# A change to a kernel

A Trainium2 kernel in raw Bass. Each change is traced through the code before it is run; then its result is given, and at the end why.

## The inputs

The reference program's inputs, by name, type and shape:

~~~text
L0_attn_x: float32 [4, 1024, 256]
L0_attn_W_kvd: float32 [256, 64]
L0_attn_b_kvd: float32 [64]
L0_attn_W_ku: float32 [64, 2048]
L0_attn_b_ku: float32 [2048]
L0_attn_W_vu: float32 [64, 2048]
L0_attn_b_vu: float32 [2048]
L0_attn_W_kr: float32 [64, 1024]
L0_attn_b_kr: float32 [1024]
L0_attn_W_qd: float32 [256, 192]
L0_attn_b_qd: float32 [192]
L0_attn_W_qu: float32 [192, 2048]
L0_attn_b_qu: float32 [2048]
L0_attn_W_qr: float32 [192, 1024]
L0_attn_b_qr: float32 [1024]
L0_attn_W_o: float32 [2048, 256]
L0_attn_b_o: float32 [256]
L0_ffn_weight: float32 [256, 256]
L0_ffn_bias: float32 [256]
~~~

## The kernel

This version passes the check below. Parts that the changes do not touch are left out, as marked.

~~~python
from contextlib import ExitStack
import numpy as np
import concourse.bass as bass
from concourse import mybir
F32 = mybir.dt.float32
F32R = mybir.dt.float32r
BF16 = mybir.dt.bfloat16
ACT = mybir.ActivationFunctionType
ALU = mybir.AluOpType
AX = mybir.AxisListType
ds = bass.ds
P = 128
NB, SEQ, HID = 4, 1024, 256
NH, HD, RD = 16, 128, 64
KVC, QC = 64, 192
NT = SEQ // P
HALF = SEQ // 2
PAIRS = NH // 2
SCALE = float(np.float32(1.0 / np.sqrt(HD + RD)))
EPS = 1e-5
MASKED = 1.0e30
LONG_SHORT = tuple((NT - 1 - n, n) for n in range(NT // 2))
BLOCKS = len(LONG_SHORT)
SCORE_ITEMS = 4
DRAIN = 3
GROUPS = 5
KEY_CHUNKS = {qt: [(c, max(256, min(HALF, (qt + 1) * P - c))) for c in range(0, (qt + 1) * P, HALF)] for qt in range(NT)}
KEY_CHUNKS[4] = [(0, 384), (384, 256)]
KEY_COLUMN = {qt: P if qt == 4 else 0 for qt in range(NT)}
assert all((long + 2) // 2 + (short + 2) // 2 == GROUPS for long, short in LONG_SHORT)
ROPE_K, QUERY_X, QUERY_Y = range(3)
PROJ_ITEMS = 3
ROPE_OPS, HI_OPS = 10, 4
LN_PIECES = 4
LN_TILES = NT // LN_PIECES
COMBINE_STEPS, REFINE_STEPS = 4, 5
PROLOGUE = (("transpose", 0, 0), ("transpose", 0, 1), ("down", 0, 0), ("down", 0, 1), ("project", 0, ROPE_K), ("project", 0, QUERY_X),
            ("project", 0, QUERY_Y), ("bias", 0, 0), ("linear", 0, 0), ("linear", 0, 1), ("natural", 0, 0), ("natural", 0, 1))
STEPS = NB * PAIRS
NEXT_PAIR = {(0, 0): (ROPE_K,), (0, 3): (QUERY_X,), (1, 1): (QUERY_Y,)}
NEXT_BATCH = {(5, 3, 0): (("transpose", 0),), (5, 3, 3): (("transpose", 1),), (6, 0, 3): (("down", 0),), (6, 1, 2): (("down", 1),),
              (6, 2, 2): (("linear", 0),), (6, 3, 2): (("linear", 1),), (7, 3, 0): (("natural", 0),), (7, 3, 2): (("natural", 1),)}
def ring_entries():
    entries = list(PROLOGUE)
    for g in range(STEPS * BLOCKS):
        m, n = divmod(g, BLOCKS)
        b, pair = divmod(m, PAIRS)
        for x in range(SCORE_ITEMS):
            if b + 1 < NB:
                entries += [(what, b + 1, k) for what, k in NEXT_BATCH.get((pair, n, x), ())]
            if m + 1 < STEPS:
                entries += [("project", m + 1, k) for k in NEXT_PAIR.get((n, x), ())]
            entries.append(("score", g, x))
    return entries
ENTRIES = ring_entries()
ITEM = {entry: i for i, entry in enumerate(ENTRIES)}
def is_block(g):
    return 0 <= g < STEPS * BLOCKS
WQ = 2 * 2 * P
WK = P
WP_COLS = 2 * WQ + 2 * WK
WV_COLS = 2 * 2 * HID
B_QU, B_KU, B_VU, B_KR, B_QR, B_DOWN = 0, NH, 2 * NH, 3 * NH, 3 * NH + PAIRS, 3 * NH + 2 * PAIRS
COLUMNS = B_DOWN + 2
LOAD_HEADS = 4
NORM_STEPS = 10
def wq_part(parts, part):
    return parts[:, part * WQ:(part + 1) * WQ].rearrange("p (a b c) -> p a b c", a=2, b=2)
def wk_part(parts, part):
    return parts[:, 2 * WQ + part * WK:][:, 0:WK]
def build(nc, x, W_kvd, b_kvd, W_ku, b_ku, W_vu, b_vu, W_kr, b_kr, W_qd, b_qd, W_qu, b_qu, W_qr, b_qr,
          W_o, b_o, W_ffn, b_ffn, cos_t, sin_t, out):
    wp_dram = nc.dram_tensor("wp_scratch", (PAIRS, P, WP_COLS), F32R).ap()
    wv_dram = nc.dram_tensor("wv_scratch", (PAIRS, P, WV_COLS), F32R).ap()
    with ExitStack() as ctx:
        def sb(name, shape, dt=F32):
            return ctx.enter_context(nc.sbuf_tensor(name, shape, dt))
        def sem(name):
            return ctx.enter_context(nc.semaphore(name))
# ... lines 80 to 107 left out
        with ExitStack() as early:
            def sb_early(name, shape, dt=F32):
                return early.enter_context(nc.sbuf_tensor(name, shape, dt))
# ... lines 111 to 121 left out
        probs_hi, probs_lo = sb("probs_hi", [P, 4, 512], F32R), sb("probs_lo", [P, 4, 512], F32R)
        u_hi = [sb(f"u_hi{w}", [P, 2 * P], F32R) for w in range(2)]
        u_pair = [sb(f"u_pair{w}", [P, 2 * P], F32R) for w in range(2)]
        acc = sb("acc", [P, NT, HID])
        q_hi.append([sb(f"q_hi1{h}", [P, SEQ], F32R) for h in range(2)])
# ... lines 127 to 129 left out
        ring = [ctx.enter_context(nc.psum_tensor(f"ring{i}", [P, SEQ], F32)) for i in range(2)]
        turn = [ctx.enter_context(nc.psum_tensor(f"turn{i}", [P, 512], F32)) for i in range(2)]
        u_ps = ctx.enter_context(nc.psum_tensor("u_ps", [P, 512], F32))
        o_ps = ctx.enter_context(nc.psum_tensor("o_ps", [P, 2, HID], F32))
# ... lines 134 to 156 left out
        evacuated = sem("evacuated")
        swap_done, rope_step, hi_step, k_lo_ready = sem("swap_done"), sem("rope_step"), sem("hi_step"), sem("k_lo_ready")
        min_ready = sem("min_ready")
        exp_ready = sem("exp_ready")
        turn_full, turned_hi, turned_ready = sem("turn_full"), sem("turned_hi"), sem("turned_ready")
        u_full, u_hi_ready, u_ready, u_copied = sem("u_full"), sem("u_hi_ready"), sem("u_ready"), sem("u_copied")
        o_full, inv_ready, acc_half, acc_ready = sem("o_full"), sem("inv_ready"), sem("acc_half"), sem("acc_ready")
        block = ctx.enter_context(nc.Block())
        SPREAD_DMAS = 4
        SWAP_DMAS = 4
        ROWS_DMAS, TURN_DMAS, ROPE_W_DMAS = 10, 4, 5
        LOADS = NH // LOAD_HEADS
        fold_ps = (u_ps[:, :], o_ps[:, :, :].rearrange("p a b -> p (a b)"))
        QA, QB, VU, KU = (slice(i * P, (i + 1) * P) for i in range(4))
        KU_BKU = slice(3 * P + 64, 4 * P + 1)
        def parts_of(p):
            return (wp, wv[0]) if p == 0 else (wp_parts[(p - 1) % 2], wv_parts[(p - 1) % 2])
        def wait_stored(engine, p):
            engine.wait_ge(parts_stored[0 if p == 0 else 1 + (p - 1) % 2], 32 * (1 if p == 0 else (p - 1) // 2 + 1))
        def slot_of(entry):
            return ITEM[entry] % 2
        def half_tiles(k):
            return slice(k * NT // 2, (k + 1) * NT // 2)
        def natural_columns(slot):
            return ring[slot][:, 0:NT // 2 * P].rearrange("p (t c) -> p t c", c=P)
        def groups_of(g):
            return [(w, qt, kt, min(2, qt + 1 - kt)) for w, qt in enumerate(LONG_SHORT[g % BLOCKS])
                    for kt in range(0, qt + 1, 2)]
        def probs_of(g, w, h):
            long, short = LONG_SHORT[g % BLOCKS]
            return probs[g % 2][h][:, (long + 1) * P * w:][:, 0:((long, short)[w] + 1) * P]
        def rope(engine, m, steps):
            slot = m % 2
            x_rows, y_rows, rows = slice(64, P), slice(0, 64), slice(0, P)
            for n in steps:
                if not (m == 0 and n == 0):
                    engine.wait_ge(rope_step, m * ROPE_OPS + n)
                if n == 0:
                    if m == 0:
                        engine.wait_ge(trig_loaded, 32)
                    engine.wait_ge(swap_done, m * (32 * SWAP_DMAS) + 16 * SWAP_DMAS)
                if n == 3:
                    engine.wait_ge(swap_done, m * (32 * SWAP_DMAS) + 32 * SWAP_DMAS)
                if m > 0 and n in (3, 9):
                    engine.wait_ge(k_lo_ready, m * 2 + (1 if n == 3 else 2))
                if n >= 8:
                    engine.wait_ge(hi_step, m * HI_OPS + n - 5)
                to, a, b, op = (
                    (k_rope[rows, :], k_rope[rows, :], cos[rows, :], ALU.mult),
                    (swapped[rows, :], swapped[rows, :], sin[rows, :], ALU.mult),
                    (k_rope[rows, :], k_rope[rows, :], swapped[rows, :], ALU.add),
                    (q_x[x_rows, :], q_x[x_rows, :], cos[x_rows, :], ALU.mult),
                    (q_y[y_rows, :], q_y[y_rows, :], cos[y_rows, :], ALU.mult),
                    (swapped[rows, :], swapped[rows, :], sin[rows, :], ALU.mult),
                    (q_x[x_rows, :], q_x[x_rows, :], swapped[x_rows, :], ALU.add),
                    (q_y[y_rows, :], q_y[y_rows, :], swapped[y_rows, :], ALU.add),
                    (q_lo[slot][0][rows, :], q_x[rows, :], q_hi[slot][0][:, :].bitcast(F32), ALU.subtract),
                    (q_lo[slot][1][rows, :], q_y[rows, :], q_hi[slot][1][:, :].bitcast(F32), ALU.subtract),
                )[n]
                engine.tensor_tensor(to, a, b, op).then_inc(rope_step, 1)
        def low_keys(engine, m, h):
            rows = (slice(64, P), slice(0, 64))[h]
            if m == 1 and h == 1:
                wait_stored(engine, PAIRS - 2)
                wait_stored(engine, PAIRS - 1)
            engine.wait_ge(rope_step, m * ROPE_OPS + (3 if m == 0 else 9 - 6 * h))
            engine.wait_ge(hi_step, m * HI_OPS + 2 - h)
            engine.tensor_tensor(k_lo[m % 2][h][rows, :], k_rope[rows, :], k_hi[m % 2][h][rows, :].bitcast(F32),
                                 ALU.subtract).then_inc(k_lo_ready, 1)
        @block.sync
        def _(sp):
            def swap(m, which):
                if which == 0:
                    sp.wait_ge(evacuated, m * PROJ_ITEMS + ROPE_K + 1)
                    if m > 0:
                        sp.wait_ge(rope_step, (m - 1) * ROPE_OPS + 8)
                else:
                    sp.wait_ge(evacuated, m * PROJ_ITEMS + PROJ_ITEMS)
                    sp.wait_ge(rope_step, m * ROPE_OPS + 3)
                for rows, source in ((0, k_rope if which == 0 else q_y), (64, k_rope if which == 0 else q_x)):
                    for a, b in ((rows, rows + 32), (rows + 32, rows)):
                        sp.dma_start(swapped[a:a + 32, :], source[b:b + 32, :]).then_inc(swap_done, 16)
            def load_wp(m):
                sp.wait_ge(ring_full, ITEM["project", m - 1, QUERY_Y] + 1)
                if m == 1:
                    wait_stored(sp, 0)
                if m < PAIRS:
                    wait_stored(sp, m)
                sp.dma_start(wp[:, :].bitcast(F32), wp_dram[ds(m % PAIRS, 1)].rearrange("a p c -> p (a c)").bitcast(F32)).then_inc(wp_loaded, 16)
            def load_wv(m):
                if m > 1:
                    sp.wait_ge(acc_ready, (m - 1) * BLOCKS * 2)
                if m < PAIRS:
                    wait_stored(sp, m)
                sp.dma_start(wv[m % 2][:, :, :, :].rearrange("p a b c -> p (a b c)").bitcast(F32),
                             wv_dram[ds(m % PAIRS, 1)].rearrange("a p c -> p (a c)").bitcast(F32)).then_inc(wv_loaded, 16)
            def load_x(b):
                sp.wait_ge(acc_ready, ((b - 1) * PAIRS + 1) * BLOCKS * 2)
                sp.dma_start(x_sb[:, :, :], x[ds(b, 1)].rearrange("a (t p) d -> p (a t) d", p=P)).then_inc(x_loaded, 16)
            def stack(b):
                sp.wait_ge(down_lo, b * 2 + 2)
                for rows, part in ((slice(0, 64), qb_kv_hi), (slice(64, P), qb_kv_lo)):
                    sp.dma_start(kv_stack[rows, :].bitcast(F32), part[64:P, :].bitcast(F32)).then_inc(stacked, 16)
                    sp.dma_start(qb_stack[rows, :].bitcast(F32), part[0:64, :].bitcast(F32)).then_inc(stacked, 16)
            def spread_keys(slot, blocks_done=None):
                if blocks_done is not None:
                    sp.wait_ge(min_ready, blocks_done * SCORE_ITEMS)
                for keys, part in ((k_hi[slot], qb_kv_hi), (k_lo[slot], qb_kv_lo)):
                    sp.dma_start(keys[0][0:64, :].bitcast(F32), part[64:P, :].bitcast(F32)).then_inc(keys_spread[slot], 16)
                    sp.dma_start(keys[1][64:P, :].bitcast(F32), part[64:P, :].bitcast(F32)).then_inc(keys_spread[slot], 16)
            def store(b, n):
                sp.wait_ge(acc_ready, (((b + 1) * PAIRS - 1) * BLOCKS + n + 1) * 2)
                for qt in LONG_SHORT[n]:
                    sp.dma_start(out[b, qt * P:(qt + 1) * P, :], acc[:, qt, :]).then_inc(stored[n], 16)
            def step(m):
                b, pair = divmod(m, PAIRS)
                if m + 1 < STEPS:
                    if pair == PAIRS - 1:
                        stack(b + 1)
                    swap(m + 1, 0)
                    if pair == PAIRS - 1:
                        spread_keys(0, m * BLOCKS)
                    if pair == 0:
                        if b == 0:
                            wait_stored(sp, PAIRS - 2)
                            wait_stored(sp, PAIRS - 1)
                        spread_keys(1, m * BLOCKS if b > 0 else None)
                    swap(m + 1, 1)
                if pair == 0 and b > 0:
                    store(b - 1, 2)
                    store(b - 1, 3)
                if m + 2 < STEPS:
                    load_wp(m + 2)
                if m + 1 < STEPS:
                    load_wv(m + 1)
                if pair == 1 and b + 1 < NB:
                    load_x(b + 1)
                if pair == PAIRS - 1:
                    store(b, 0)
                    store(b, 1)
            def load_heads(turn):
                if turn >= 2:
                    sp.wait_ge(head_turned, (turn - 1) * LOAD_HEADS)
                heads = slice(turn * LOAD_HEADS * HD, (turn + 1) * LOAD_HEADS * HD)
                for to, source in ((qu_a, W_qu[0:P, heads]), (qu_b, W_qu[P:QC, heads]), (ku, W_ku[:, heads]), (vu, W_vu[:, heads])):
                    sp.dma_start(to[turn % 2][:, :], source).then_inc(turn_loaded[turn % 2], 16)
            def load_row(to, source):
                sp.dma_start(to, source).then_inc(rows_loaded, 16)
# ... lines 305 to 324 left out
            stack(0)
            swap(0, 0)
            spread_keys(0)
            swap(0, 1)
            load_wp(1)
            for m in range(STEPS):
                step(m)
            store(NB - 1, 2)
            store(NB - 1, 3)
            for n in range(BLOCKS):
                sp.wait_ge(stored[n], 32 * NB)
        @block.gpsimd
        def _(pool):
            def residual(b):
                if b > 0:
                    pool.wait_ge(xn_ready, b * LN_PIECES)
                else:
                    pool.wait_ge(xn0_ready, 2)
                    pool.wait_ge(bias_left, 1)
                for t in range(NT):
                    pool.tensor_tensor(x_sb[:, t, :], x_sb[:, t, :], bias_out[:, :], ALU.add).then_inc(residual_ready, 1)
            def combine(b):
                mean, diff, squares = (moments[:, i, :] for i in range(3))
                done = (b - 1) * COMBINE_STEPS
                pool.wait_ge(stats_ready, b * LN_PIECES)
                pool.tensor_tensor(mean, stats[:, :, 1], stats[:, :, 4], ALU.add)
                pool.tensor_tensor(diff, stats[:, :, 1], stats[:, :, 4], ALU.subtract)
                pool.tensor_tensor(squares, stats[:, :, 2], stats[:, :, 5], ALU.add).then_inc(combine_step, 1)
                pool.wait_ge(combine_step, done + 1)
                pool.tensor_scalar(mean, mean, -0.5, None, ALU.mult)
                pool.tensor_scalar(diff, diff, 0.5, None, ALU.mult)
                pool.tensor_scalar(squares, squares, 1.0 / HID, EPS, ALU.mult, ALU.add).then_inc(combine_step, 1)
                pool.wait_ge(combine_step, done + 2)
                pool.tensor_tensor(diff, diff, diff, ALU.mult).then_inc(combine_step, 1)
                pool.wait_ge(combine_step, done + 3)
                pool.tensor_tensor(var_eps[:, :], diff, squares, ALU.add).then_inc(combine_step, 1)
                pool.wait_ge(combine_step, done + 4)
            def refine(b):
                done = (b - 1) * REFINE_STEPS
                pool.wait_ge(inverse_ready, b)
                pool.tensor_tensor(newton[:, :], rstd[:, :], rstd[:, :], ALU.mult).then_inc(refine_step, 1)
                pool.wait_ge(refine_step, done + 1)
                pool.tensor_tensor(newton[:, :], newton[:, :], var_eps[:, :], ALU.mult).then_inc(refine_step, 1)
                pool.wait_ge(refine_step, done + 2)
                pool.tensor_scalar(newton[:, :], newton[:, :], -0.5, 1.5, ALU.mult, ALU.add).then_inc(refine_step, 1)
                pool.wait_ge(refine_step, done + 3)
                pool.tensor_tensor(rstd[:, :], rstd[:, :], newton[:, :], ALU.mult).then_inc(refine_step, 1)
                pool.wait_ge(refine_step, done + 4)
                pool.tensor_tensor(shift[:, :], moments[:, 0, :], rstd[:, :], ALU.mult).then_inc(refine_step, 1)
                pool.wait_ge(refine_step, done + 5)
            def down_low(b, k):
                pool.wait_ge(down_hi, b * 2 + k + 1)
                pool.tensor_tensor((qa_lo, qb_kv_lo)[k][:, :], (down_a, down_b)[k], (qa_hi, qb_kv_hi)[k][:, :].bitcast(F32),
                                   ALU.subtract).then_inc(down_lo, 1)
                pool.wait_ge(down_lo, b * 2 + k + 1)
            def step(m):
                b, pair = divmod(m, PAIRS)
                more = b + 1 < NB
                if m + 1 == STEPS:
                    return
                rope(pool, m + 1, range(0, 3))
                low_keys(pool, m + 1, 1)
                if more and pair in (3, 4):
                    pool.wait_ge(k_lo_ready, (m + 1) * 2 + 1)
                    (combine, refine)[pair - 3](b + 1)
                rope(pool, m + 1, range(3, 8))
                if more and pair == 6:
                    pool.wait_ge(rope_step, (m + 1) * ROPE_OPS + 8)
                    down_low(b + 1, 0)
                    down_low(b + 1, 1)
                rope(pool, m + 1, range(8, 9))
                low_keys(pool, m + 1, 0)
                rope(pool, m + 1, range(9, 10))
                if more and pair == 5:
                    pool.wait_ge(rope_step, (m + 1) * ROPE_OPS + ROPE_OPS)
                    residual(b + 1)
                    pool.wait_ge(residual_ready, (b + 2) * NT)
            def rope_columns(p):
                if p >= 3:
                    wait_stored(pool, p - 2)
                to = parts_of(p)[0]
                done = p * 2
                for part in range(2):
                    for h in range(2):
                        other = slice(64 - 64 * h, P - 64 * h)
                        head = slice((p * 2 + h) * RD, (p * 2 + h + 1) * RD)
                        q_to, k_to = wq_part(to, part)[:, h, :, other], wk_part(to, part)[:, other]
                        if part == 0:
                            pool.tensor_copy(q_to, qr[:, :, head])
                            last = pool.tensor_copy(k_to, kr[:, head])
                        else:
                            pool.tensor_tensor(q_to, qr[:, :, head], wq_part(to, 0)[:, h, :, other].bitcast(F32), ALU.subtract)
                            last = pool.tensor_tensor(k_to, kr[:, head], wk_part(to, 0)[:, other].bitcast(F32), ALU.subtract)
                    last.then_inc(rope_w_ready, 1)
                    pool.wait_ge(rope_w_ready, done + part + 1)
            def store_parts(p):
                pool.wait_ge(fold_lo, p * 2 + 2)
                parts, values = parts_of(p)
                stored_p = parts_stored[0 if p == 0 else 1 + (p - 1) % 2]
                pool.dma_start(wp_dram[p].bitcast(F32), parts[:, :].bitcast(F32)).then_inc(stored_p, 16)
                pool.dma_start(wv_dram[p].bitcast(F32), values[:, :, :, :].rearrange("p a b c -> p (a b c)").bitcast(F32)).then_inc(stored_p, 16)
            pool.memset(ident[:, :], 0.0).then_inc(ident_made, 1)
            pool.wait_ge(ident_made, 1)
            pool.affine_select(out=ident[:, :], in_=ident[:, :], compare_op=ALU.not_equal, fill=1.0, base=0,
                               pattern=[[-1, P]], channel_multiplier=1).then_inc(ident_made, 1)
            def load_rope_w(to, source):
                pool.dma_start(to, source).then_inc(rope_w_loaded, 16)
            load_rope_w(qr[:, 0, :], W_qr[0:P, :])
            for rows in (slice(0, 64), slice(64, P)):
                load_rope_w(qr[rows, 1, :], W_qr[P:QC, :])
                load_rope_w(kr[rows, :], W_kr)
            pool.dma_start(ffn[:, :, :], W_ffn.rearrange("(c p) n -> p c n", p=P)).then_inc(ffn_loaded, 16)
            for i, bias in enumerate((b_o, b_ffn)):
                pool.dma_start(b_rows[:, i, :], bias.partition_broadcast(P)).then_inc(b_rows_loaded, 16)
            pool.dma_start(cos[:, :], cos_t).then_inc(trig_loaded, 16)
            pool.dma_start(sin[:, :], sin_t).then_inc(trig_loaded, 16)
            pool.memset(mask_bf[:, :], 0.0).then_inc(ident_made, 1)
            pool.memset(ones[:, :], 1.0).then_inc(ident_made, 1)
            pool.memset(nat_wc[:, :], 0.0).then_inc(ident_made, 1)
            pool.wait_ge(ident_made, 5)
            pool.affine_select(out=mask_bf[:, :], in_=mask_bf[:, :], compare_op=ALU.is_ge, fill=MASKED, base=0,
# ... lines 446 to 450 left out
            for rows in range(2):
                last = pool.tensor_scalar(qr[:, rows, :], qr[:, rows, :], -SCALE, None, ALU.mult)
            last.then_inc(rope_scaled, 1)
            pool.wait_ge(rope_scaled, 1)
# ... lines 455 to 465 left out
            store_parts(PAIRS - 1)
            for m in range(STEPS):
                step(m)
        @block.scalar
        def _(act):
            def leave(what, b, k):
                entry = (what, b, k)
                act.wait_ge(ring_full, ITEM[entry] + 1)
                full = ring[slot_of(entry)][:, :]
                if what == "transpose":
                    act.activation(xn_t[:, k, :], full, ACT.Identity).then_inc(xnt_ready, 1)
                elif what == "down":
                    act.activation((down_a, down_b)[k], full, ACT.Identity, bias=b_down[:, k:k + 1]).then_inc(down_ready, 1)
                elif what == "natural":
                    act.wait_ge(c_ready, b * 2 + k + 1)
                    act.activation(nat_full[:, half_tiles(k), :], natural_columns(slot_of(entry))[:, :, 0:KVC], ACT.Identity).then_inc(nat_left, 1)
            def project_left(m, k):
                entry = ("project", m, k)
                act.wait_ge(ring_full, ITEM[entry] + 1)
                if k == ROPE_K and m > 0:
                    act.wait_ge(k_lo_ready, m * 2)
                if m == 0:
                    act.wait_ge(fold_lo, 2)
                act.activation((k_rope, q_x, q_y)[k][:, :], ring[slot_of(entry)][:, :], ACT.Identity,
                               bias=bias_p[:, ds(m % PAIRS, 1), k]).then_inc(evacuated, 1)
            def evacuate(g, k):
                if g // BLOCKS + 1 < STEPS:
                    project_left(g // BLOCKS + 1, k)
            def next_inverse(b):
                if b < NB:
                    act.wait_ge(combine_step, b * COMBINE_STEPS)
                    act.activation(log[:, :], var_eps[:, :], ACT.Ln).then_inc(log_ready, 1)
                    act.wait_ge(log_ready, b)
                    act.activation(rstd[:, :], log[:, :], ACT.Exp, scale=-0.5).then_inc(inverse_ready, 1)
            def next_apply(b, piece):
                if b < NB:
                    act.wait_ge(refine_step, b * REFINE_STEPS)
                    for t in range(piece * LN_TILES, (piece + 1) * LN_TILES):
                        last = act.activation(xn[:, t, :], x_sb[:, t, :], ACT.Identity, scale=rstd[:, t:t + 1], bias=shift[:, t:t + 1])
                    last.then_inc(xn_ready, 1)
            def next_left(what, b, k):
                if b < NB:
                    leave(what, b, k)
            def down_high(b, k):
                act.wait_ge(down_ready, b * 2 + k + 1)
                act.activation((qa_hi, qb_kv_hi)[k][:, :], (down_a, down_b)[k], ACT.Identity).then_inc(down_hi, 1)
            def next_down_high(b, k):
                if b < NB:
                    act.wait_ge(ring_full, ITEM["project", b * PAIRS - 1, QUERY_Y] + 1)
                    down_high(b, k)
            def natural_high(b):
                act.wait_ge(nat_left, b * 2 + 2)
                act.activation(kv_nat[:, :, 0:KVC], nat_full, ACT.Identity).then_inc(nat_hi, 1)
            def high_keys_of(m):
                if m == 1:
                    wait_stored(act, PAIRS - 2)
                    wait_stored(act, PAIRS - 1)
                act.wait_ge(rope_step, m * ROPE_OPS + 3)
                for h, rows in ((1, slice(0, 64)), (0, slice(64, P))):
                    act.activation(k_hi[m % 2][h][rows, :], k_rope[rows, :], ACT.Identity).then_inc(hi_step, 1)
            def high_queries_of(m, h):
                act.wait_ge(rope_step, m * ROPE_OPS + 7 + h)
                act.activation(q_hi[m % 2][h][:, :], (q_x, q_y)[h][:, :], ACT.Identity).then_inc(hi_step, 1)
            def high_keys(g):
                if g // BLOCKS + 1 < STEPS:
                    high_keys_of(g // BLOCKS + 1)
            def high_queries(g, h):
                if g // BLOCKS + 1 < STEPS:
                    high_queries_of(g // BLOCKS + 1, h)
            def exponent(g, x):
                if not is_block(g):
                    return
                h, w = divmod(x, 2)
                act.wait_ge(min_ready, g * SCORE_ITEMS + x + 1)
                p = probs_of(g, w, h)
                r = (g * SCORE_ITEMS + x) % 8
                act.activation(p, p, ACT.Exp, scale=-1.0, bias=row_min[:, r:r + 1],
                               accum_out=row_sum[:, g % 4, w, h:h + 1]).then_inc(exp_ready, 1)
            def turned_high(g, i):
                if not is_block(g):
                    return
                width, r = groups_of(g)[i][3] * 2 * P, g * GROUPS + i
                act.wait_ge(turn_full, r + 1)
                act.activation(probs_hi[:, r % 4, 0:width], turn[r % 2][:, 0:width], ACT.Identity).then_inc(turned_hi, 1)
            def u_high(g, w):
                if is_block(g):
                    act.wait_ge(u_full, g * 2 + w + 1)
                    act.activation(u_hi[w][:, :], u_ps[:, 0:2 * P], ACT.Identity).then_inc(u_hi_ready, 1)
                if w == 1 and (g + 1) % (PAIRS * BLOCKS) == 0 and g + 1 < STEPS * BLOCKS:
                    natural_high((g + 1) // (PAIRS * BLOCKS))
            def u_again(g, w):
                if not is_block(g):
                    return
                act.wait_ge(u_hi_ready, g * 2 + w + 1)
                act.activation(u_pair[w][64:P, :], u_hi[w][0:64, :].bitcast(F32), ACT.Identity).then_inc(u_copied, 1)
            def sequence(g):
                b, pair, n = g // (PAIRS * BLOCKS), g // BLOCKS % PAIRS, g % BLOCKS
                if n == 0:
                    evacuate(g, ROPE_K)
                    turned_high(g - 1, 0)
                    u_again(g - 2, 0)
                    u_high(g - 2, 1)
                    turned_high(g - 1, 1)
                    if pair == 4:
                        next_inverse(b + 1)
                    turned_high(g - 1, 2)
                    if pair == 5:
                        next_apply(b + 1, 1)
                    turned_high(g - 1, 3)
                    exponent(g, 0)
                    exponent(g, 1)
                    u_high(g - 1, 0)
                    u_again(g - 2, 1)
                    exponent(g, 2)
                    turned_high(g - 1, 4)
                    u_again(g - 1, 0)
                    if pair == 6:
                        next_left("down", b + 1, 0)
                    evacuate(g, QUERY_X)
                    turned_high(g, 0)
                    turned_high(g, 1)
                    exponent(g, 3)
                    high_keys(g)
                    if pair == 5:
                        next_apply(b + 1, 2)
                    evacuate(g, QUERY_Y)
                    u_high(g - 1, 1)
                    turned_high(g, 2)
                elif n == 1:
                    exponent(g, 0)
                    u_again(g - 2, 1)
                    if pair == 6:
                        next_down_high(b + 1, 0)
                        next_left("down", b + 1, 1)
                    turned_high(g - 1, 3)
                    exponent(g, 1)
                    exponent(g, 2)
                    turned_high(g - 1, 4)
                    u_high(g - 1, 0)
                    turned_high(g, 0)
                    if pair == 5:
                        next_apply(b + 1, 3)
                    u_again(g - 1, 0)
                    if pair == 4:
                        next_apply(b + 1, 0)
                    exponent(g, 3)
                    u_high(g - 1, 1)
                    turned_high(g, 1)
                    turned_high(g, 2)
                elif n == 2:
                    exponent(g, 0)
                    turned_high(g - 1, 3)
                    if pair == 6:
                        next_down_high(b + 1, 1)
                    u_again(g - 2, 1)
                    exponent(g, 1)
                    exponent(g, 2)
                    turned_high(g - 1, 4)
                    if pair == 5:
                        next_left("transpose", b + 1, 0)
                    if pair == 7:
                        next_left("natural", b + 1, 0)
                    u_high(g - 1, 0)
                    exponent(g, 3)
                    turned_high(g, 0)
                    u_again(g - 1, 0)
                    high_queries(g, 0)
                    u_high(g - 1, 1)
                    turned_high(g, 1)
                else:
                    exponent(g, 0)
                    turned_high(g - 1, 2)
                    high_queries(g, 1)
                    if pair == 7:
                        next_left("natural", b + 1, 1)
                    exponent(g, 1)
                    turned_high(g - 1, 3)
                    if pair == 5:
                        next_left("transpose", b + 1, 1)
                    u_again(g - 2, 1)
                    turned_high(g - 1, 4)
                    exponent(g, 2)
                    u_high(g - 1, 0)
                    exponent(g, 3)
            def head_turned_high(i):
                act.wait_ge(head_turned, i + 1)
                if i >= 2:
                    act.wait_ge(fold_full, i - 1)
                act.activation(turned[i % 2][:, 4 * P:4 * P + 1], cols[:, B_KU + i:B_KU + i + 1], ACT.Identity)
                act.activation(turned[i % 2][:, 0:4 * P], turn[i % 2][:, :], ACT.Identity).then_inc(turned_w_ready, 1)
            def folded_high(i):
                p, h = divmod(i, 2)
                act.wait_ge(fold_full, i + 1)
                if p >= 3 and h == 0:
                    wait_stored(act, p - 2)
                f, (parts, values) = fold_ps[i % 2], parts_of(p)
                folded = f[:, 0:130].rearrange("p (b c) -> p b c", b=2)[:, :, 0:64]
                act.activation(wq_part(parts, 0)[:, h, :, 64 * h:64 * h + 64], folded, ACT.Identity, scale=-SCALE)
                act.activation(values[:, h, 0, :], f[:, 256:512], ACT.Identity)
                act.activation(values[0:64, h, 1, :], f[0:64, 256:512], ACT.Identity).then_inc(fold_hi, 1)
            def first_inverse():
                act.wait_ge(norm_step, 5)
                act.activation(log[:, :], var_eps[:, :], ACT.Ln).then_inc(norm_log, 1)
                act.wait_ge(norm_log, 1)
                act.activation(rstd[:, :], log[:, :], ACT.Exp, scale=-0.5).then_inc(norm_inverse, 1)
            def first_apply():
                act.wait_ge(norm_step, NORM_STEPS)
                for t in range(NT // 2, NT):
                    last = act.activation(xn[:, t, :], x_sb[:, t, :], ACT.Identity, scale=rstd[:, t:t + 1], bias=shift[:, t:t + 1])
                last.then_inc(xn0_ready, 1)
            act.preload_act_table_set("natural_log_exp_and_others")
            for c in range(2):
                act.dma_start(wo[:, c * LOAD_HEADS:(c + 1) * LOAD_HEADS, :],
                              W_o[c * LOAD_HEADS * P:(c + 1) * LOAD_HEADS * P, :].rearrange("(h p) n -> p h n", p=P)).then_inc(wo_loaded[c], 16)
            act.wait_ge(cols_ready, 1)
            head_turned_high(0)
            head_turned_high(1)
            first_inverse()
            for i in range(NH):
                folded_high(i)
                if i + 2 < NH:
                    head_turned_high(i + 2)
                if i == 0:
                    first_apply()
                elif i == 1:
                    leave("transpose", 0, 0)
                    leave("transpose", 0, 1)
                elif i == 2:
                    for k in range(2):
                        leave("down", 0, k)
                        down_high(0, k)
                elif i == 5:
                    for k in (ROPE_K, QUERY_X, QUERY_Y):
                        project_left(0, k)
                elif i == 7:
# ... lines 701 to 705 left out
            leave("natural", 0, 1)
            for g in range(STEPS * BLOCKS + DRAIN):
                sequence(g)
        @block.vector
        def _(dve):
            def leave(what, b, k):
                entry = (what, b, k)
                if what == "natural":
                    dve.wait_ge(ring_full, ITEM[entry] + 1)
                    dve.tensor_tensor(c_t[b % 2][:, half_tiles(k), :], natural_columns(slot_of(entry))[:, :, KVC:KVC + NH],
                                      c0[:, :].unsqueeze(1).to_broadcast([P, NT // 2, NH]), ALU.add).then_inc(c_ready, 1)
                elif what == "linear":
                    dve.wait_ge(residual_ready, b * NT + NT)
                    dve.wait_ge(ring_full, ITEM[entry] + 1)
                    some = half_tiles(k)
                    dve.tensor_tensor(x_sb[:, some, :], ring[slot_of(entry)][:, :].rearrange("p (t n) -> p t n", n=HID), x_sb[:, some, :],
                                      ALU.add).then_inc(linear_ready, 1)
            def next_left(what, b, k):
                if b < NB:
                    leave(what, b, k)
            def first_down_low(k):
                dve.wait_ge(down_hi, k + 1)
                dve.tensor_tensor((qa_lo, qb_kv_lo)[k][:, :], (down_a, down_b)[k], (qa_hi, qb_kv_hi)[k][:, :].bitcast(F32),
                                  ALU.subtract).then_inc(down_lo, 1)
            def next_statistics(b, piece):
                if b < NB:
                    if piece == 0:
                        dve.wait_ge(x_loaded, b * 16)
                    for t in range(piece * LN_TILES, (piece + 1) * LN_TILES):
                        last = dve.bn_stats(stats[:, t, :], x_sb[:, t, :])
                    last.then_inc(stats_ready, 1)
            def natural_low(b):
                dve.wait_ge(nat_hi, b + 1)
                dve.tensor_tensor(kv_nat[:, :, KVC:2 * KVC], nat_full, kv_nat[:, :, 0:KVC].bitcast(F32), ALU.subtract).then_inc(nat_ready, 1)
            def minimum(g, x):
                if not is_block(g):
                    return
                h, w = divmod(x, 2)
# ... lines 744 to 752 left out
            def turned_low(g, i):
                if not is_block(g):
                    return
                width, r = groups_of(g)[i][3] * 2 * P, g * GROUPS + i
                dve.wait_ge(turned_hi, r + 1)
                dve.tensor_tensor(probs_lo[:, r % 4, 0:width], turn[r % 2][:, 0:width],
                                  probs_hi[:, r % 4, 0:width].bitcast(F32), ALU.subtract).then_inc(turned_ready, 1)
            def u_low(g, w):
                if is_block(g):
                    dve.wait_ge(u_hi_ready, g * 2 + w + 1)
                    dve.tensor_tensor(u_pair[w][0:64, :], u_ps[0:64, 0:2 * P], u_hi[w][0:64, :].bitcast(F32), ALU.subtract).then_inc(u_ready, 1)
                if w == 1 and (g + 1) % (PAIRS * BLOCKS) == 0 and g + 1 < STEPS * BLOCKS:
                    natural_low((g + 1) // (PAIRS * BLOCKS))
            def invert_sums(g):
                if not is_block(g):
                    return
                dve.wait_ge(exp_ready, (g + 1) * SCORE_ITEMS)
                dve.reciprocal(row_inv[:, g % 4, :, :], row_sum[:, g % 4, :, :]).then_inc(inv_ready, 1)
            def accumulate(g, w, h):
                if not is_block(g):
                    return
                b, pair, n = g // (PAIRS * BLOCKS), g // BLOCKS % PAIRS, g % BLOCKS
                qt, done = LONG_SHORT[n][w], g * 2 + w + 1
                inv, start = row_inv[:, g % 4, w, h:h + 1], acc
                if h == 0:
# ... lines 778 to 783 left out
                    dve.wait_ge(inv_ready, g + 1)
                    dve.wait_ge(o_full, done)
                else:
                    dve.wait_ge(acc_half, done)
# ... lines 788 to 875 left out
            def bias_columns():
                dve.wait_ge(cols_full, 1)
                dve.tensor_copy(cols[:, :], turn[0][:, 0:COLUMNS]).then_inc(cols_ready, 1)
                dve.wait_ge(cols_ready, 1)
                dve.tensor_copy(bias_p[:, :, ROPE_K], cols[:, B_KR:B_KR + PAIRS])
                for rows, k in ((slice(64, P), QUERY_X), (slice(0, 64), QUERY_Y)):
                    dve.tensor_scalar(bias_p[rows, :, k], cols[rows, B_QR:B_QR + PAIRS], -SCALE, None, ALU.mult)
                dve.tensor_tensor(bprod[:, :], cols[:, B_QU:B_QU + NH], cols[:, B_KU:B_KU + NH], ALU.mult).then_inc(bias_step, 1)
            def first_moments():
# ... lines 885 to 893 left out
                dve.wait_ge(norm_step, 2)
                dve.tensor_scalar(mean, mean, -0.5, None, ALU.mult)
                dve.tensor_scalar(diff, diff, 0.5, None, ALU.mult)
                dve.tensor_scalar(squares, squares, 1.0 / HID, EPS, ALU.mult, ALU.add).then_inc(norm_step, 1)
                dve.wait_ge(norm_step, 3)
# ... lines 899 to 916 left out
            def folded_low(i):
                p, h = divmod(i, 2)
                to = slice(64 * h, 64 * h + 64)
                f, (parts, values) = fold_ps[i % 2], parts_of(p)
                chunks = f[:, 0:130].rearrange("p (b c) -> p b c", b=2)
                dve.wait_ge(fold_hi, i + 1)
                dve.scalar_tensor_tensor(out=wq_part(parts, 1)[:, h, :, to], in0=chunks[:, :, 0:64], scalar=-SCALE,
                                         in1=wq_part(parts, 0)[:, h, :, to].bitcast(F32), op0=ALU.mult, op1=ALU.subtract)
                dve.tensor_tensor(values[64:P, h, 1, :], f[64:P, 256:512], values[64:P, h, 0, :].bitcast(F32), ALU.subtract)
                dve.tensor_scalar(bias_p[to, p:p + 1, QUERY_X + h], f[to, 130:131], -SCALE, None, ALU.mult)
                dve.tensor_scalar(wc_a[:, i:i + 1], chunks[:, 0, 64:65], SCALE, None, ALU.mult)
                dve.tensor_scalar(nat_wc[0:64, KVC + i:KVC + i + 1], chunks[0:64, 1, 64:65], SCALE, None, ALU.mult).then_inc(fold_lo, 1)
            def binary_ffn():
                dve.wait_ge(ffn_loaded, 16)
                dve.tensor_reduce(alpha[:, :], ffn[:, :, :], AX.X, ALU.add, apply_absolute_value=True).then_inc(ffn_step, 1)
                dve.tensor_scalar(ffn_bin[:, :, :], ffn[:, :, :], 0.0, 2.0, ALU.is_ge, ALU.mult).then_inc(ffn_step, 1)
                dve.wait_ge(ffn_step, 2)
                dve.tensor_scalar(alpha[:, :], alpha[:, :], 1.0 / HID, None, ALU.mult).then_inc(ffn_step, 1)
                dve.wait_ge(ffn_step, 3)
                for o in range(2):
# ... lines 937 to 942 left out
            def value_bias(load):
                dve.wait_ge(wo_loaded[load], 16)
                for h in range(load * LOAD_HEADS, (load + 1) * LOAD_HEADS):
                    bias = cols[:, B_VU + h:B_VU + h + 1]
                    if h == 0:
                        dve.tensor_scalar(bias_acc[:, :], wo[:, h, :], bias, None, ALU.mult).then_inc(bias_step, 1)
                    else:
                        dve.wait_ge(bias_step, h + 1)
                        dve.scalar_tensor_tensor(out=bias_acc[:, :], in0=wo[:, h, :], scalar=bias, in1=bias_acc[:, :], op0=ALU.mult,
                                                 op1=ALU.add).then_inc(bias_step, 1)
            def output_bias():
                dve.wait_ge(b_rows_loaded, 32)
                dve.tensor_tensor(bias_out[:, :], b_rows[:, 0, :], b_rows[:, 1, :], ALU.add).then_inc(bias_step, 1)
            def bias_leave():
                entry = ("bias", 0, 0)
                full = ring[slot_of(entry)]
                dve.wait_ge(bias_step, NH + 2)
                dve.wait_ge(ring_full, ITEM[entry] + 1)
                dve.tensor_tensor(bias_out[:, :], full[:, 0:HID], bias_out[:, :], ALU.add)
                dve.tensor_scalar(c0[:, :], full[:, HID:HID + NH], SCALE, None, ALU.mult)
                dve.tensor_copy(ffn_t[:, :, :].rearrange("p a c -> p (a c)"), full[:, HALF:SEQ]).then_inc(bias_left, 1)
            bias_columns()
# ... lines 965 to 967 left out
            for i in range(NH):
# ... lines 969 to 978 left out
                elif i == 5:
                    rope(dve, 0, range(0, 3))
                elif i == 6:
                    value_bias(3)
# ... lines 983 to 986 left out
                elif i == 8:
                    rope(dve, 0, range(3, 8))
                elif i == 9:
                    bias_leave()
                elif i == 11:
                    rope(dve, 0, range(8, ROPE_OPS))
                elif i >= 14:
                    leave("linear", 0, i - 14)
            dve.wait_ge(bias_left, 1)
            leave("natural", 0, 0)
            leave("natural", 0, 1)
            for g in range(STEPS * BLOCKS + DRAIN):
                sequence(g)
        @block.tensor
        def _(pe):
# ... lines 1002 to 1019 left out
            def begin(what, b, k):
                if b == NB:
                    return
                entry = (what, b, k)
# ... lines 1024 to 1085 left out
            def project(g, k):
                if g // BLOCKS + 1 < STEPS:
                    project_pair(g // BLOCKS + 1, k)
            def mask(g, x):
                if not is_block(g):
                    return
                qt, entry = LONG_SHORT[g % BLOCKS][x % 2], ("score", g, x)
                slot_left(entry)
                pe.matmul(ring[slot_of(entry)][:, KEY_COLUMN[qt] + qt * P:KEY_COLUMN[qt] + (qt + 1) * P], ident_bf[:, :], mask_bf[:, :],
                          start=True, stop=False, skip_group_check=True)
            def scores(g, x, c):
                if not is_block(g):
                    return
                h, w = divmod(x, 2)
# ... lines 1100 to 1106 left out
                masked = c == len(KEY_CHUNKS[qt]) - 1
                pe.matmul(to, qh, kh[:, keys], start=not masked, stop=False, skip_group_check=masked)
                pe.matmul(to, qh, kl[:, keys], start=False, stop=False, skip_group_check=masked)
                mm = pe.matmul(to, ql, kh[:, keys], start=False, stop=True, skip_group_check=masked)
                if masked:
                    mm.then_inc(ring_full, 1)
            def turn_group(g, i, *masked):
                if not is_block(g):
                    for block_g, x in masked:
                        mask(block_g, x)
# ... lines 1117 to 1132 left out
            def weigh_group(g, i):
                if not is_block(g):
                    return
                w, qt, first_kt, tiles = groups_of(g)[i]
# ... lines 1137 to 1148 left out
            def output(g, w):
                if not is_block(g):
                    return
                m, n = divmod(g, BLOCKS)
# ... lines 1153 to 1155 left out
                pe.wait_ge(u_ready, count + 1)
                pe.wait_ge(u_copied, count + 1)
                if count > 0:
                    pe.wait_ge(acc_ready, count)
                for h in range(2):
                    head = slice(h * P, (h + 1) * P)
                    pe.matmul(o_ps[:, h, :], u_hi[w][:, head], wv[slot][:, h, 0, :], start=True, stop=False)
                    mm = pe.matmul(o_ps[:, h, :], u_pair[w][:, head], wv[slot][:, h, 1, :], start=False, stop=True)
                mm.then_inc(o_full, 1)
            def head_ready(g, h):
                if not is_block(g):
                    return
                m = g // BLOCKS
                b, pair = divmod(m, PAIRS)
                if pair < 2 and h == 0:
                    pe.wait_ge(keys_spread[m % 2], (b + 1) * (16 * SPREAD_DMAS))
                pe.wait_ge(rope_step, m * ROPE_OPS + ROPE_OPS - 1 + h)
                pe.wait_ge(hi_step, m * HI_OPS + HI_OPS - 1 + h)
                pe.wait_ge(k_lo_ready, m * 2 + 2)
            def sequence(g):
                b, pair, n = g // (PAIRS * BLOCKS), g // BLOCKS % PAIRS, g % BLOCKS
# ... lines 1177 to 1288 left out
            def fold(i):
                pe.wait_ge(turned_w_ready, i + 1)
                if i % LOAD_HEADS == 0:
                    pe.wait_ge(wo_loaded[i // LOAD_HEADS], 16)
                if i >= 2:
                    pe.wait_ge(fold_lo, i - 1)
                w, f = turned[i % 2], fold_ps[i % 2]
                pe.matmul(f[:, 0:65], w[:, QA], w[:, KU_BKU], start=True, stop=True)
                pe.matmul(f[:, 65:130], w[:, QB], w[:, KU_BKU], start=True, stop=True)
                pe.matmul(f[:, 130:131], w[:, KU], cols[:, B_QU + i:B_QU + i + 1], start=True, stop=True)
                pe.matmul(f[:, 256:512], w[:, VU], wo[:, i, :], start=True, stop=True).then_inc(fold_full, 1)
# ... lines 1300 to 1335 left out
            begin("natural", 0, 1)
            for g in range(STEPS * BLOCKS + DRAIN):
                sequence(g)
_INS = ["L0_attn_x", "L0_attn_W_kvd", "L0_attn_b_kvd", "L0_attn_W_ku", "L0_attn_b_ku", "L0_attn_W_vu", "L0_attn_b_vu",
        "L0_attn_W_kr", "L0_attn_b_kr", "L0_attn_W_qd", "L0_attn_b_qd", "L0_attn_W_qu", "L0_attn_b_qu", "L0_attn_W_qr",
        "L0_attn_b_qr", "L0_attn_W_o", "L0_attn_b_o", "L0_ffn_weight", "L0_ffn_bias"]
def rope_tables():
    steps = np.arange(0, RD, 2, dtype=np.float32) / np.float32(RD)
    inv_freq = np.float32(1.0) / np.power(np.float32(10000.0), steps, dtype=np.float32)
    angle = np.arange(SEQ, dtype=np.float32)[None, :] * inv_freq[:, None]
    cos, sin = np.cos(angle), np.sin(angle)
    return np.concatenate([cos] * 4, 0), np.concatenate([-sin, sin, -sin, sin], 0)
def kernel(**inputs):
# ... lines 1349 to 1354 left out
    for name, a in given:
        a = np.ascontiguousarray(a)
        arrays[f"in_{name}"] = a
        args.append(nc.dram_tensor(f"in_{name}", a.shape, mybir.dt.from_np(a.dtype), kind="ExternalInput").ap())
    out = nc.dram_tensor("out_0", (NB, SEQ, HID), F32, kind="ExternalOutput").ap()
# ... lines 1360 to 1363 left out
~~~

## The check

Each version is built for the chip and then run in the instruction-level simulator with its race detector on. The run must end, and the outputs must be finite and agree with the reference within bounds. A version can fail by a data race, a semaphore race, a deadlock, NaN or inf, wrong values, a read of memory that it has not written, or a refusal by the build. The simulator fills memory that was never written with NaN and refuses most reads of bytes that still belong to an earlier tile. The race detector takes semaphore waits and drains, with what follows from them, as order. Queue order serves between TensorE's matmuls and transposes, except in the row-tile case below; on another engine it does not order a compute instruction's write after an earlier compute instruction's read, whatever the distance. It also counts as data races, when nothing orders them, two engines on one PSUM bank and 32-partition quadrant, reads included; two matmuls from different row tiles of one tiling mode into one bank and quadrant; and two Pool instructions in which different Q7 cores both read or both write the same 16 partitions, the cores being counted from each operand's start partition. A wait on an engine's compute instruction covers its earlier compute instructions. Most reads of SBUF or PSUM bytes last written under another tensor's name are refused, padding included.

## Change 1, to the kernel above

~~~diff
--- before.py
+++ after.py
@@ -377,17 +377,43 @@
                 pool.tensor_tensor((qa_lo, qb_kv_lo)[k][:, :], (down_a, down_b)[k], (qa_hi, qb_kv_hi)[k][:, :].bitcast(F32),
                                    ALU.subtract).then_inc(down_lo, 1)
                 pool.wait_ge(down_lo, b * 2 + k + 1)
+            def u_again(g, w, roped=None):
+                if not is_block(g):
+                    return
+                if roped is not None:
+                    pool.wait_ge(rope_step, roped)
+                pool.wait_ge(u_hi_ready, g * 2 + w + 1)
+                if g >= 1:
+                    pool.wait_ge(o_full, g * 2 + w - 1)
+                pool.tensor_copy(u_pair[w][64:P, :], u_hi[w][0:64, :].bitcast(F32)).then_inc(u_copied, 1)
+                pool.wait_ge(u_copied, g * 2 + w + 1)
             def step(m):
                 b, pair = divmod(m, PAIRS)
-                more = b + 1 < NB
+                more, g, roped = b + 1 < NB, m * BLOCKS, (m + 1) * ROPE_OPS
+                u_again(g - 2, 0, m * ROPE_OPS + ROPE_OPS)
+                u_again(g - 2, 1)
                 if m + 1 == STEPS:
-                    return
-                rope(pool, m + 1, range(0, 3))
+                    for later in range(g - 1, STEPS * BLOCKS):
+                        for w in range(2):
+                            u_again(later, w)
+                    return
+                rope(pool, m + 1, range(0, 1))
+                u_again(g - 1, 0, roped + 1)
+                rope(pool, m + 1, range(1, 3))
                 low_keys(pool, m + 1, 1)
+                pool.wait_ge(k_lo_ready, (m + 1) * 2 + 1)
+                u_again(g - 1, 1)
                 if more and pair in (3, 4):
                     pool.wait_ge(k_lo_ready, (m + 1) * 2 + 1)
                     (combine, refine)[pair - 3](b + 1)
-                rope(pool, m + 1, range(3, 8))
+                rope(pool, m + 1, range(3, 4))
+                u_again(g, 0, roped + 4)
+                rope(pool, m + 1, range(4, 5))
+                u_again(g, 1, roped + 5)
+                rope(pool, m + 1, range(5, 7))
+                u_again(g + 1, 0, roped + 7)
+                rope(pool, m + 1, range(7, 8))
+                u_again(g + 1, 1, roped + 8)
                 if more and pair == 6:
                     pool.wait_ge(rope_step, (m + 1) * ROPE_OPS + 8)
                     down_low(b + 1, 0)
@@ -550,20 +576,16 @@
             def u_high(g, w):
                 if is_block(g):
                     act.wait_ge(u_full, g * 2 + w + 1)
+                    if g >= 1:
+                        act.wait_ge(u_copied, g * 2 + w - 1)
                     act.activation(u_hi[w][:, :], u_ps[:, 0:2 * P], ACT.Identity).then_inc(u_hi_ready, 1)
                 if w == 1 and (g + 1) % (PAIRS * BLOCKS) == 0 and g + 1 < STEPS * BLOCKS:
                     natural_high((g + 1) // (PAIRS * BLOCKS))
-            def u_again(g, w):
-                if not is_block(g):
-                    return
-                act.wait_ge(u_hi_ready, g * 2 + w + 1)
-                act.activation(u_pair[w][64:P, :], u_hi[w][0:64, :].bitcast(F32), ACT.Identity).then_inc(u_copied, 1)
             def sequence(g):
                 b, pair, n = g // (PAIRS * BLOCKS), g // BLOCKS % PAIRS, g % BLOCKS
                 if n == 0:
                     evacuate(g, ROPE_K)
                     turned_high(g - 1, 0)
-                    u_again(g - 2, 0)
                     u_high(g - 2, 1)
                     turned_high(g - 1, 1)
                     if pair == 4:
@@ -575,10 +597,8 @@
                     exponent(g, 0)
                     exponent(g, 1)
                     u_high(g - 1, 0)
-                    u_again(g - 2, 1)
                     exponent(g, 2)
                     turned_high(g - 1, 4)
-                    u_again(g - 1, 0)
                     if pair == 6:
                         next_left("down", b + 1, 0)
                     evacuate(g, QUERY_X)
@@ -593,7 +613,6 @@
                     turned_high(g, 2)
                 elif n == 1:
                     exponent(g, 0)
-                    u_again(g - 2, 1)
                     if pair == 6:
                         next_down_high(b + 1, 0)
                         next_left("down", b + 1, 1)
@@ -605,7 +624,6 @@
                     turned_high(g, 0)
                     if pair == 5:
                         next_apply(b + 1, 3)
-                    u_again(g - 1, 0)
                     if pair == 4:
                         next_apply(b + 1, 0)
                     exponent(g, 3)
@@ -617,7 +635,6 @@
                     turned_high(g - 1, 3)
                     if pair == 6:
                         next_down_high(b + 1, 1)
-                    u_again(g - 2, 1)
                     exponent(g, 1)
                     exponent(g, 2)
                     turned_high(g - 1, 4)
@@ -628,7 +645,6 @@
                     u_high(g - 1, 0)
                     exponent(g, 3)
                     turned_high(g, 0)
-                    u_again(g - 1, 0)
                     high_queries(g, 0)
                     u_high(g - 1, 1)
                     turned_high(g, 1)
@@ -642,7 +658,6 @@
                     turned_high(g - 1, 3)
                     if pair == 5:
                         next_left("transpose", b + 1, 1)
-                    u_again(g - 2, 1)
                     turned_high(g - 1, 4)
                     exponent(g, 2)
                     u_high(g - 1, 0)
~~~

### Trace

1. The diff, hunk by hunk.
- Hunk 1 (Pool): adds `u_again(g, w, roped)`, with waits on `rope_step`, `u_hi_ready`, `o_full` and `u_copied`, and a `tensor_copy` from `u_hi[w][0:64]` to `u_pair[w][64:P]`. `step` splits the `rope` calls, places eight copies among them and adds a wait on `k_lo_ready`. The last step copies the remaining blocks.
- Hunk 2 (ScalarE): `u_high` gains `wait_ge(u_copied, g * 2 + w - 1)`. The ScalarE `u_again` is removed, along with its wait on `u_hi_ready`.
- Hunks 2 to 8: remove the `u_again` calls from `sequence` for n = 0, 1, 2, 3.

2. Count and order of `u_copied`. `step(0)` has g = 0; blocks -2 and -1 return at once, and it copies (0,0), (0,1), (1,0), (1,1), giving values 1 to 4. `step(1)` has g = 4 and copies blocks 2, 3, 4, 5, giving 5 to 12. `step(15)` has g = 60 and copies blocks 58 to 61. `step(31)` has g = 124, copies block 122, then `range(123, 128)`, ending at 256. Every (g, w) is copied once, in order, and value g*2+w+1 belongs to (g, w). Only Pool increments, and it waits for each increment, so the semaphore is unambiguous.

3. Legality. Both operands are in SBUF, 4 bytes wide, [64, 256]; no PSUM is touched. Pool already writes an F32R destination with `tensor_copy` in `rope_columns`, with the same instruction and dtypes. The move from partition 0 to partition 64 is new on Pool: every printed Pool compute instruction starts input and output on one partition. The Trainium skill does not say whether the build refuses this, and the check's own wording about cores "counted from each operand's start partition" allows for operands with different starts. This stays an open risk, not a finding.

4. `u_hi[w]`. Is the read ordered after the write? `pool.wait_ge(u_hi_ready, g * 2 + w + 1)` waits on the activation's own increment. Is the next write ordered after the read? `u_high(g, w)` waits for `u_copied >= g*2+w-1`, which is the copy of (g-1, w): for g = 5, w = 0 that is 9 = 4*2+0+1. That line closes it.

5. `u_pair[w][64:P]`. TensorE's `output` waits for `u_copied >= count + 1` before reading. The overwrite waits for `o_full >= g*2+w-1`, the value raised by the last matmul of `output(g-1, w)`; for g = 5, w = 1 that is 10. VectorE's `u_low` writes rows 0:64, which are disjoint SBUF partitions.

6. Pool neighbours under the Q7-core rule. The copy writes partitions 64 to 127 with cores 0 to 3 as counted from its start, so any unordered full-width Pool write would conflict.
- Before each copy: at the step's start `roped = m*10+10` covers rope 9 of the preceding step, which is the last instruction issued. After `range(0, 1)` the wait is `roped + 1`. After `low_keys` the wait on `k_lo_ready` at (m+1)*2+1 is its own increment. After ropes 3, 4, 6 and 7 the waits are +4, +5, +7 and +8, each equal to n+1.
- After each copy: `pool.wait_ge(u_copied, g * 2 + w + 1)` holds the queue until it completes.
No Pool instruction overlaps a copy.

7. New blocking. Pool now waits for ScalarE's `u_high`, and ScalarE waits for Pool's `rope_step`. Does ScalarE ever wait on a rope that Pool has queued behind a copy of a later `u_high`? For step m, with g = 4m, the ScalarE order of the relevant instructions is:
- n = 0: `evacuate(ROPE_K)`, `u_high(g-2, 1)`, `u_high(g-1, 0)`, `evacuate(QUERY_X)`, `high_keys(g)`, `evacuate(QUERY_Y)`, `u_high(g-1, 1)`.
- n = 1: `u_high(g, 0)`, `u_high(g, 1)`.
- n = 2: `u_high(g+1, 0)`, `high_queries(.., 0)`, `u_high(g+1, 1)`.
- n = 3: `high_queries(.., 1)`, `u_high(g+2, 0)`.

8. Matching against Pool's order.
- `high_keys` needs `rope_step >= roped+3`. Pool has only copies up to (g-1, 0) ahead of rope 2, and their `u_high` calls precede `high_keys`.
- `low_keys(.., 1)` needs `hi_step` from `high_keys`; the copy (g-1, 1) follows it and needs `u_high(g-1, 1)`, which waits for the copy (g-2, 1), already done.
- `high_queries(.., 0)` needs `roped+7`, that is rope 6. The copies ahead of rope 6 are (g, 0) and (g, 1), whose `u_high` calls lie in n = 1. The copy (g+1, 0) follows rope 6.
- `high_queries(.., 1)` needs `roped+8`, that is rope 7. Ahead of it is the copy (g+1, 0), from n = 2.
- `u_high(g+1, 1)` waits for the copy (g, 1), and `u_high(g+2, 0)` for (g+1, 0); both are earlier in Pool's queue.
- Next step's `evacuate(ROPE_K)` needs `k_lo_ready >= (m+2)*2`, from `low_keys(.., 0)`, behind the copy (g+1, 1), whose `u_high` is in n = 2.
Each wait points backwards.

9. Batch work on Pool.
- `combine` (pair 3) and `refine` (pair 4) follow the copy (g-1, 1). `next_inverse` runs a step later. `next_apply(b+1, 0)` at pair 4, n = 1 needs `refine`, whose preceding copy depends on n = 0 only.
- `down_low` at pair 6 follows the copy (g+1, 1) and needs `next_down_high(.., 1)` from n = 2. Its printed consumer `stack(b + 1)` is issued at pair 7.
- `residual(b + 1)` sits at the end of pair 5's step. VectorE's `leave("linear")` needs it in pair 6.
None of these is awaited before the `u_high` it now follows, as far as printed.

10. TensorE. `output(g, w)` now needs Pool's copy, which sits behind ropes and swaps. The copies (g-2, *) follow rope 9 of step m, which needs `hi_step` from n = 3 of the preceding step. In the passing version (g-2, 0) was copied after `evacuate(g, ROPE_K)`, later than that. The copy (g-1, 0) follows rope 0, needing `evacuated` for ROPE_K, as before in ScalarE order. The copy (g, 0) follows rope 3, needing the QUERY_Y evacuation of n = 0, which preceded it before as well. The added `o_full` wait names `output(g-1, w)`, a full block earlier. The TensorE and VectorE `sequence` bodies and the head of `output` are left out, so the placement of each `output` is not checked.

11. Removed waits. ScalarE lost only waits on its own `u_hi_ready`. These also covered earlier ScalarE instructions, but the rewrite of `u_hi[w]` is now ordered through `u_copied`, which follows `u_hi_ready` of (g-1, w). Reuse of `probs_hi` and `row_sum` passes through TensorE and VectorE semaphores, in lines partly left out.

12. Weighing. No certain fault appears in the printed lines. The open risks, in the order they would be met, are a refusal of the partition-shifting Pool copy at build, then a cycle through the unprinted TensorE order. The riskiest new access is ScalarE's rewrite of `u_hi[w]` against Pool's read, closed by `act.wait_ge(u_copied, g * 2 + w - 1)`. The forecast is a pass.

Verdict before the run: it passes the check (chance of passing: 66 in 100).

### Result

The version passed the check. It also gave the right result on a Trainium2 chip.

## Why change 1 passed

A near version failed with a data race:

~~~text
RaceCondition: Serialization hazard (Pool instruction with Q7 core 0 writing SBUF partitions 64-79 then Pool instruction with Q7 core 4 writing SBUF partitions 64-79): the earlier instruction is Pool instruction #121 and engine Pool is only synchronized with Pool instructions through #120 when the current instruction issues; two Q7 cores both reading, or both writing, the same 16 SBUF partitions at the same time can corrupt data and hang the Pool engine (seen on trn2 hardware). Make the Pool engine wait for the earlier instruction's completion before it issues the current one.
Earlier instruction:
[cut]
~~~

From that version to this one (the hunks that bear on the fault; 2 others are left out):

~~~diff
--- before.py
+++ after.py
@@ -378,15 +378,18 @@
                                    ALU.subtract).then_inc(down_lo, 1)
                 pool.wait_ge(down_lo, b * 2 + k + 1)
-            def u_again(g, w):
+            def u_again(g, w, roped=None):
                 if not is_block(g):
                     return
+                if roped is not None:
+                    pool.wait_ge(rope_step, roped)
                 pool.wait_ge(u_hi_ready, g * 2 + w + 1)
                 if g >= 1:
                     pool.wait_ge(o_full, g * 2 + w - 1)
                 pool.tensor_copy(u_pair[w][64:P, :], u_hi[w][0:64, :].bitcast(F32)).then_inc(u_copied, 1)
+                pool.wait_ge(u_copied, g * 2 + w + 1)
             def step(m):
                 b, pair = divmod(m, PAIRS)
-                more, g = b + 1 < NB, m * BLOCKS
-                u_again(g - 2, 0)
+                more, g, roped = b + 1 < NB, m * BLOCKS, (m + 1) * ROPE_OPS
+                u_again(g - 2, 0, m * ROPE_OPS + ROPE_OPS)
                 u_again(g - 2, 1)
                 if m + 1 == STEPS:
@@ -404,11 +408,11 @@
                     (combine, refine)[pair - 3](b + 1)
                 rope(pool, m + 1, range(3, 4))
-                u_again(g, 0)
+                u_again(g, 0, roped + 4)
                 rope(pool, m + 1, range(4, 5))
-                u_again(g, 1)
+                u_again(g, 1, roped + 5)
                 rope(pool, m + 1, range(5, 7))
-                u_again(g + 1, 0)
+                u_again(g + 1, 0, roped + 7)
                 rope(pool, m + 1, range(7, 8))
-                u_again(g + 1, 1)
+                u_again(g + 1, 1, roped + 8)
                 if more and pair == 6:
                     pool.wait_ge(rope_step, (m + 1) * ROPE_OPS + 8)
~~~

The weak place is the new Pool copy into `u_pair[w][64:P, :]`. The deciding rule comes from the check and the message. Cores are counted from the operand's start partition, so core 0 writes partitions 64-79 in this copy, while core 4 writes them in a full-width instruction. Queue order does not separate the two.

The message, cut as printed, does not name the pair. It is likely `u_again(g, 1)` in `step(0)`, followed by rope 5, which writes `swapped[rows, :]` on all partitions. Rope 5 waits only for `rope_step >= 15`, raised by rope 4 just before the copy. That fits "synchronized ... through #120" with #121 still open.

The trailing `pool.wait_ge(u_copied, g * 2 + w + 1)` closes this order. The `roped` waits at the step's start and after rope 0 guard the reverse order, since ropes 9 and 0 are full-width. Those after ropes 3, 4, 6 and 7 follow half-width ropes, in which cores 0 to 3 read and write no partition that another core uses in the copy. Removing the `roped` waits alone was not run. The passing kernel has the same pattern: `low_keys` with h = 0 writes partitions 64 to 127 before the full-width rope 9, and `engine.wait_ge(k_lo_ready, ...)` at n = 9 protects it.

The write-against-write rule, and the harm "seen on trn2 hardware", come from the message. The near version on a chip: not run.

The trace in hindsight. Step 6 decided it, naming the core rule and the wait after each copy.

Step 6 is false in "which is the last instruction issued". After pair 5 with `more`, the last is the add in `residual`, covered by `pool.wait_ge(residual_ready, (b + 2) * NT)`.

Step 12 ranked ScalarE's rewrite of `u_hi[w]` as riskiest, but the race shown is Pool against Pool. Removing ScalarE's wait alone: not run.

Step 3's "same instruction and dtypes" rests on unprinted allocations. Step 5 rests on the unprinted `count`, and steps 9 to 11 rest partly on left-out lines.

The result settles both open doubts: the build accepts the partition-shifting copy, which gave right values on the chip, and no cycle arose through TensorE's order.

To carry over. When an instruction is added to the Pool queue, count the Q7 cores from each operand's start partition for it and for every Pool instruction, before or after it, that no wait or drain orders against it. Find a completion wait on each side wherever different cores both read or both write the same 16 partitions, even in different tensors.
